# A change to a kernel

A Trainium2 kernel in raw Bass. Each change is traced through the code before it is run; then its result is given, and at the end why.

## The inputs

From the reference program:

~~~python
kernel_name = 'mk_flamingo_gated_d2_seqx_r8_593f73'
~~~

The reference program's inputs, by name, type and shape:

~~~text
x: float32 [16, 128, 128]
ctx_1024: float32 [16, 77, 128]
fside_BxS2_0: float32 [16, 77]
g_xattn: float32 [2]
g_ffn: float32 [2]
L0_xattn_W_out: float32 [128, 128]
L0_xattn_b_out: float32 [128]
L0_ffn_expert_sel: float32 [16, 128]
L0_ffn_keys: float32 [16, 128, 32]
L0_ffn_values: float32 [16, 32, 128]
L0_ffn_route_scale: float32 [1]
L1_xattn_Wq: float32 [128, 1024]
L1_xattn_Wk: float32 [128, 1024]
L1_xattn_Wv: float32 [128, 1024]
L1_xattn_Wo: float32 [1024, 128]
L1_ffn_Wg: float32 [8, 128]
L1_ffn_W1: float32 [8, 128, 512]
L1_ffn_b1: float32 [8, 512]
L1_ffn_W2: float32 [8, 512, 128]
L1_ffn_b2: float32 [8, 128]
~~~

## The kernel

This version passes the check below. Parts that the changes do not touch are left out, as marked.

~~~python
from collections import namedtuple
from contextlib import ExitStack
import numpy as np
import concourse.bass as bass
from concourse import mybir
ALU = mybir.AluOpType
ACT = mybir.ActivationFunctionType
AX = mybir.AxisListType
F32 = mybir.dt.float32
F32R = mybir.dt.float32r
BF16 = mybir.dt.bfloat16
U32 = mybir.dt.uint32
P = 128
EPS = 1e-5
BIG = float(1 << 20)
def gated_layers_kernel(nc, t, out):
    NB, NQ, D = t["x"].shape[1], t["x"].shape[0], t["x"].shape[2]
    NK = t["ind"].shape[0]
    NH = t["wqT"].shape[0] * t["wqT"].shape[1] // 64
    HD = 64
    NE0 = t["selT"].shape[1]
    H0 = t["keys"].shape[1]
    ES = H0 // NE0
    TOPK0 = 4
    NE = t["wgT"].shape[1]
    HID = t["w1"].shape[2]
    MC = HID // P
    T = NB * NQ
    CAP = int(round(2 * T * 1.05 / NE))
    ST = -(-CAP // P)
    TAIL = CAP - (ST - 1) * P
    HALF = CAP // 2
    RW = D + 4
    HCUT = [0, 5, 10, 16]
    GB = 4
    GN = GB * NK
    assert NQ == D == P and NH == 16 and CAP % 2 == 0
    ctx = ExitStack()
    with ctx:
        def sb(name, shape, dt=F32):
            return ctx.enter_context(nc.sbuf_tensor(name, shape, dt))
        def sem(name):
            return ctx.enter_context(nc.semaphore(name))
        x_sb = sb("x_sb", [P, NB, D])
        res = sb("res", [P, NB, D])
        G = sb("G", [P, NB, NH * NK])
        ctxT = sb("ctxT", [P, NB * NK])
        ctx_split = sb("ctx_split", [P, 2, NB * NK], F32R)
        wv_hi = sb("wv_hi", [P, NH * HD], F32R)
        wv_lo = sb("wv_lo", [P, NH * HD], F32R)
        m_hi = sb("m_hi", [P, NH * P], F32R)
        m_lo = sb("m_lo", [P, NH * P], F32R)
        stage = sb("stage", [P, 4, NH * HD])
# ... lines 54 to 56 left out
        vals = sb("vals", [P, H0 // P, D])
        wo = sb("wo", [P, NH * HD // P, D])
# ... lines 59 to 62 left out
        gates = sb("gates", [P, 5])
        tg = sb("tg", [P, 4])
        valg = sb("valg", [P, 1])
        ident = sb("ident", [P, P])
        ones_bf = sb("ones_bf", [P, P], BF16)
        before = sb("before", [P, P], BF16)
# ... lines 69 to 131 left out
        def over_g(n):
            a = cut[0]
            cut[0] += n
            assert cut[0] <= NB * NH * NK
            return g_flat[:, a:a + n]
# ... lines 137 to 142 left out
        YS = ((0, 2), (2, ST - 1), (ST - 1, ST))
# ... lines 144 to 147 left out
        banks = [ctx.enter_context(nc.psum_tensor(f"bank{n}", [P, 512], F32)) for n in range(8)]
        B0, B1, B2, B3, B4, B5, B6, B7 = banks
        slots_dram = nc.dram_tensor("slots", [NE * CAP, RW], F32, kind="Internal").ap()
        names = """ld_m ld_ctx ld_gates ld_wv ld_x ld_w ld_b2 consts tanh_ready xb_ready m_mm m_hi_ready m_lo_ready
        ctx_split wv_hi_ready wv_split g_mm g_act g_dve scaled
        st0 st1 st2 st3 mv0 mv1 mv2 mv3 ve0 ve1 ve2 ve3 rs0 rs1 rs2 rs3 xn0 xn1 xn2 xn3
        xn0_t xn1_t xn2_t xn3_t xnT0 xnT1 xnT2 xnT3
        ctA_ready s0_mm nm0_ready p0_ready v0_mm v0_ready ri0_ready p0_t p0T_ready o0_mm x1_ready
# ... lines 156 to 164 left out
        S = namedtuple("Semaphores", names)(*[sem(n) for n in names])
        block = ctx.enter_context(nc.Block())
        LAG = 5
        Batches = namedtuple("Batches", "i l n0 n1 n2 n3 n4")
        def at(eng, s, n):
            if not isinstance(n, int) or n > 0:
                eng.wait_ge(s, n)
        def own_wait(eng):
            eng.wait_ge(S.consts, 1)
        def pipeline(eng, step):
            def batches(i):
                if not isinstance(i, int):
                    return Batches(i, *[i - k for k in range(LAG + 1)])
                return Batches(i, *[i - k if 0 <= i - k < NB else None for k in range(LAG + 1)])
            for i in range(LAG + 1):
                step(batches(i))
            with eng.Fori(LAG + 2, NB + 1) as i:
                step(batches(i - 1))
            for i in range(NB, NB + LAG):
                step(batches(i))
        def bank_read(pe, n, *readings):
            for s, per, nth, place, ago in readings:
                b = n.i - 1 - place - ago
                if not isinstance(b, int) or 0 <= b < NB:
                    pe.wait_ge(s, per * b + nth)
                    return
        def cols(n, w):
            return bass.ds(n * w, w) if not isinstance(n, int) else slice(n * w, n * w + w)
        def one(n):
            return bass.ds(n, 1) if not isinstance(n, int) else slice(n, n + 1)
        def row_of(tensor, n):
            return tensor[:, one(n), :].rearrange("p o d -> p (o d)")
        @block.sync
        def _(sp):
            sp.dma_start(stage[:, 0, :], t["wqT"].rearrange("p m d -> p (m d)")).then_inc(S.ld_m, 16)
            sp.dma_start(stage[:, 1, :], t["wkT"].rearrange("p m d -> p (m d)")).then_inc(S.ld_m, 16)
            sp.dma_start(ctxT[:, :], t["ctxT"]).then_inc(S.ld_ctx, 16)
            sp.dma_start(x_sb[:, :, :], t["x"]).then_inc(S.ld_x, 16)
            for g, at_g in ((t["g_xattn"], 0), (t["g_ffn"], 2), (t["rscale"], 4)):
                n = g.shape[1]
                sp.dma_start(gates[:, at_g:at_g + n], g.broadcast_to([P, n])).then_inc(S.ld_gates, 16)
            sp.dma_start(bout[:, :], t["bout"].broadcast_to([P, D])).then_inc(S.ld_gates, 16)
            sp.dma_start(stage[:, 2, :], t["wv"]).then_inc(S.ld_wv, 16)
# ... lines 208 to 219 left out
            def step(n):
                if n.n0 is not None:
                    at(sp, S.s0_mm, n.n0)
                    at(sp, S.v0_mm, n.n0)
                    sp.dma_start(ctA[:, :], t["ctxT"][:, cols(n.n0, NK)]).then_inc(S.ctA_ready, 16)
                if n.n2 is not None:
                    at(sp, S.v1_mm, 2 * n.n2)
                    sp.dma_start(ctD[:, :, :].bitcast(F32), ctx_split[:, :, cols(n.n2, NK)].bitcast(F32)).then_inc(S.ctD_ready, 16)
                if n.n4 is not None:
                    sp.wait_ge(S.x3_ready, n.n4 + 1)
                    sp.dma_start(out[cols(n.n4, P), :], row_of(res, n.n4)).then_inc(S.out_rows, 16)
            sp.wait_ge(S.ctx_split, 2)
            pipeline(sp, step)
            def load(e, n):
                at(sp, S.xeT_mm, e - 1)
                at(sp, S.tok_conv, e - 1)
                if isinstance(e, int):
                    lo = slice(e * CAP, e * CAP + (ST - 1) * P)
                    hi = slice(e * CAP + (ST - 1) * P, (e + 1) * CAP)
                else:
                    lo = bass.ds(e * CAP, (ST - 1) * P)
                    hi = bass.ds(e * CAP + (ST - 1) * P, TAIL)
                sp.dma_start(xe[n][:, 0:ST - 1, :],
                             slots_dram[lo, :].rearrange("(s p) c -> p s c", p=P)).then_inc((S.xe_load0, S.xe_load1)[n], 16)
                sp.dma_start(xe[n][0:TAIL, ST - 1, :], slots_dram[hi, :]).then_inc((S.xe_load0, S.xe_load1)[n], 16)
            def weights(e, n):
                at(sp, S.y_mm, 3 * (e - 1))
                sp.dma_start(w1_sb[n], t["w1"][one(e), :, :].rearrange("o p h -> p (o h)")).then_inc((S.w_load0, S.w_load1)[n], 16)
                sp.dma_start(w2_sb[n], t["w2"][one(e), :, :, :].rearrange("o p m d -> p (o m) d")).then_inc((S.w_load0, S.w_load1)[n], 16)
# ... lines 249 to 265 left out
        def _(pool):
# ... lines 267 to 283 left out
            pool.affine_select(out=before[:, :], in_=ones_bf[:, :], compare_op=ALU.is_gt, fill=0.0, base=0,
                               pattern=[[1, P]], channel_multiplier=-1).then_inc(S.consts, 1)
            pool.wait_ge(S.tanh_ready, 1)
            pool.tensor_scalar(bout[:, :], bout[:, :], tg[:, 0:1], None, ALU.mult).then_inc(S.xb_ready, 1)
            pool.wait_ge(S.xb_ready, 1)
            pool.wait_ge(S.ld_x, 16)
            pool.tensor_tensor(res[:, :, :], x_sb[:, :, :], bout[:, None, :].broadcast_to([P, NB, D]),
                               ALU.add).then_inc(S.xb_ready, 1)
            pool.wait_ge(S.mv0, 1)
            pool.tensor_tensor(ve0[:, :], mv0[:, :, 1], eps[:, :].broadcast_to([P, NB]), ALU.add).then_inc(S.ve0, 1)
            pool.wait_ge(S.ve0, 1)
            pool.tensor_tensor(rs0[:, :], ve0[:, :], mhalf[:, :].broadcast_to([P, NB]), ALU.pow).then_inc(S.rs0, 1)
            pool.tensor_tensor(valg[:, :], tg[:, 2:3], gates[:, 4:5], ALU.mult).then_inc(S.scaled, 1)
            pool.wait_ge(S.scaled, 1)
            pool.wait_ge(S.ld_w, 16 * 8)
            pool.tensor_scalar(vals[:, :, :], vals[:, :, :], valg[:, :], None, ALU.mult).then_inc(S.scaled, 1)
            pool.wait_ge(S.ld_wv, 16)
            pool.tensor_copy(wv_hi[:, :], stage[:, 2, :]).then_inc(S.wv_hi_ready, 1)
            pool.wait_ge(S.wv_hi_ready, 1)
            pool.tensor_tensor(wv_lo[:, :], stage[:, 2, :], wv_hi[:, :].bitcast(F32), ALU.subtract).then_inc(S.wv_split, 1)
            pool.tensor_scalar(wo[:, :, :], wo[:, :, :], tg[:, 1:2], None, ALU.mult).then_inc(S.scaled, 1)
            def rstd(k, n):
                at(pool, [S.xn0, S.xn1, S.xn2, S.xn3][k], n)
                pool.wait_ge([S.ve0, S.ve1, S.ve2, S.ve3][k], n + 1)
                pool.tensor_tensor(rs[k][:, :], ve[k][:, :], mhalf[:, :], ALU.pow).then_inc([S.rs0, S.rs1, S.rs2, S.rs3][k], 1)
            def var_eps(k, n):
                pool.wait_ge([S.mv0, S.mv1, S.mv2, S.mv3][k], n + 1)
                pool.tensor_tensor(ve[k][:, :], mv[k][:, 1:2], eps[:, :], ALU.add).then_inc([S.ve0, S.ve1, S.ve2, S.ve3][k], 1)
            def step(n):
                if n.n2 is not None:
                    at(pool, S.v1_ready, 2 * n.n2)
                    pool.tensor_copy(indD[:, :], ind[:, one(n.n2)]).then_inc(S.indD_ready, 1)
                if n.n1 is not None:
                    var_eps(2, n.n1)
                if n.n4 is not None:
                    at(pool, S.sc0_done, 16 * n.n4)
                    at(pool, S.sc1_done, 16 * n.n4)
                    pool.tensor_copy(rows[:, :, D:D + 1], token[:, one(n.n4)][:, None, :].broadcast_to([P, 2, 1])).then_inc(S.tok_ready, 1)
                if n.n1 is not None:
                    rstd(2, n.n1)
                if n.n2 is not None:
                    pool.wait_ge(S.ri1_ready, n.n2 + 1)
                    at(pool, S.p1_t, 4 * n.n2)
                    pool.tensor_tensor(p1n[:, :, :], p1[:, :, :], ri1[:, :, None].broadcast_to([P, NH, NK]),
                                       ALU.mult).then_inc(S.p1n_ready, 1)
                if n.n0 is not None:
                    var_eps(1, n.n0)
                    rstd(1, n.n0)
                if n.n4 is not None:
                    k = 1 + n.n4
                    pool.wait_ge(S.pos_ready, k)
                    pool.wait_ge(S.carry_ready, k)
                    at(pool, S.sidx_ready, n.n4)
                    pool.tensor_tensor(slot[:, :, :], pos[:, :, :], sgn[:, :, :], ALU.mult).then_inc(S.slot_a, 1)
                    pool.wait_ge(S.slot_a, k + 1)
                    pool.tensor_tensor(pos[:, 1, :], pos[:, 1, :], carry[:, 0, :], ALU.add).then_inc(S.slot_c, 1)
                    pool.tensor_tensor(slot[:, :, :], slot[:, :, :], slot0[:, :, :], ALU.add).then_inc(S.slot_b, 1)
                    own_wait(pool)
                    pool.wait_ge(S.slot_c, k)
                    pool.tensor_scalar(over[:, :, :], pos[:, :, :], float(CAP), BIG, ALU.is_ge, ALU.mult).then_inc(S.slot_d, 1)
                    pool.wait_ge(S.slot_b, k)
                    pool.wait_ge(S.slot_d, k)
                    pool.tensor_tensor(slot[:, :, :], slot[:, :, :], over[:, :, :], ALU.add).then_inc(S.slot_e, 1)
                    pool.wait_ge(S.slot_e, k)
                    pool.tensor_tensor(slot[:, :, :], slot[:, :, :], oh[:, :, :], ALU.mult).then_inc(S.slot_f, 1)
                    own_wait(pool)
                    pool.wait_ge(S.sidx_ready, k)
                    pool.wait_ge(S.cw_ready, k)
                    pool.wait_ge(S.tok_ready, k)
                    if isinstance(n.n4, int) and n.n4 == 0:
                        pool.wait_ge(S.init_rows, 32 * NE)
                    for c, done in ((0, S.sc0_done), (1, S.sc1_done)):
                        pool.indirect_dma_start(slots_dram, bass.IndirectOffsetOnAxis(ap=sidx[:, c:c + 1], axis=0),
                                                rows[:, c, :], None, bounds_check=NE * CAP - 1,
                                                oob_is_err=False).then_inc(done, 16)
                if n.n3 is not None:
                    var_eps(3, n.n3)
                    rstd(3, n.n3)
# ... lines 362 to 364 left out
            def bias(e, n):
                at(pool, S.h_ready, 2 * MC * (e - 1))
                pool.tensor_copy(b1e[n][:, :], b1[:, cols(e, MC)]).then_inc(S.b1_ready, 1)
# ... lines 368 to 392 left out
        def _(pe):
# ... lines 394 to 401 left out
            pe.wait_ge(S.m_lo_ready, 8)
            pe.wait_ge(S.ctx_split, 2)
            def g_group(g):
                for h in range(NH):
                    k = NH // 2 * g + h // 2
                    at(pe, S.g_act if h % 2 == 0 else S.g_dve, k - 3)
                    c = cols(g, GN)
                    w = slice(P * h, P * h + P)
                    dst = banks[h % 8][:, 0:GN]
                    pe.matmul(dst, m_hi[:, w], ctx_split[:, 0, c], start=True, stop=False)
                    pe.matmul(dst, m_hi[:, w], ctx_split[:, 1, c], start=False, stop=False)
                    pe.matmul(dst, m_lo[:, w], ctx_split[:, 0, c], start=False, stop=True).then_inc(S.g_mm, 1)
            g_group(0)
            with pe.Fori(1, NB // GB) as g:
                g_group(g)
            pe.wait_ge(S.g_act, NB // GB * NH // 2)
            pe.wait_ge(S.g_dve, NB // GB * NH // 2)
            pe.wait_ge(S.scaled, 3)
            pe.wait_ge(S.wv_split, 1)
            pe.wait_ge(S.consts, 1)
            pe.wait_ge(S.ld_w, 16 * 8)
            def context(bank, heads):
                for h in heads:
                    mm = pe.matmul(bank[HD * (h % 2):HD * (h % 2) + HD, P * (h // 2 % 4):P * (h // 2 % 4) + P],
                                   v1[:, HD * h:HD * h + HD], p1T[:, P * h:P * h + P], start=True, stop=True)
                return mm
            def values(j, bank):
                c = slice(512 * j, 512 * j + 512)
                pe.matmul(bank[0:NK, :], ctD[:, 0, :], wv_hi[:, c], start=True, stop=False)
                pe.matmul(bank[0:NK, :], ctD[:, 0, :], wv_lo[:, c], start=False, stop=False)
                pe.matmul(bank[0:NK, :], ctD[:, 1, :], wv_hi[:, c], start=False, stop=True).then_inc(S.v1_mm, 1)
            def scores(j, n, bank):
                a, b = HCUT[j] * NK, HCUT[j + 1] * NK
                pe.matmul(bank[:, 0:b - a], xnT[2][:, :], row_of(G, n)[:, a:b], start=True, stop=True).then_inc(S.s1_mm, 1)
            def probs_t(j, bank):
                for h in range(4 * j, 4 * j + 4):
                    mm = pe.transpose(bank[0:NK, P * (h % 4):P * (h % 4) + P], p1n[:, h, :], ident[:, :])
                mm.then_inc(S.p1_t, 1)
            def step(n):
                if n.n0 is not None:
                    pe.wait_ge(S.xn0, n.n0 + 1)
                    at(pe, S.hw_ready, n.n0)
                    pe.transpose(B1[:, 0:P], xn[0][:, :], ident[:, :]).then_inc(S.xn0_t, 1)
                if n.n3 is not None:
                    pe.wait_ge(S.v1_ready, 2 * n.n3 + 2)
                    pe.wait_ge(S.p1T_act, 2 * n.n3 + 2)
                    context(B5, range(8, 12))
                if n.n0 is not None:
                    pe.wait_ge(S.ctA_ready, 16 * n.n0 + 16)
                    at(pe, S.x2_ready, n.n0)
                    pe.matmul(B0[0:NK, 0:D], ctA[:, :], woutT[:, :], start=True, stop=True).then_inc(S.v0_mm, 1)
                    pe.wait_ge(S.xnT0, n.n0 + 1)
                    pe.matmul(B1[:, 0:NK], xnT[0][:, :], ctA[:, :], start=True, stop=True).then_inc(S.s0_mm, 1)
                if n.n2 is not None:
                    pe.wait_ge(S.ctD_ready, 16 * n.n2 + 16)
                    bank_read(pe, n, (S.x3_ready, 1, 1, 3, 1), (S.p1_exp, 3, 1, 1, 1), (S.v1_ready, 2, 1, 2, 1))
                    values(0, B2)
# ... lines 459 to 462 left out
                if n.n0 is not None:
                    pe.wait_ge(S.v0_ready, n.n0 + 1)
                    pe.wait_ge(S.p0_ready, n.n0 + 1)
                    pe.transpose(B0[0:NK, 0:P], p0[:, :], ident[:, :]).then_inc(S.p0_t, 1)
                if n.n3 is not None:
                    pe.wait_ge(S.p1T_dve, 2 * n.n3 + 2)
                    context(B5, range(12, 16)).then_inc(S.pv_mm, 1)
                if n.n4 is not None:
                    pe.wait_ge(S.xnT3, n.n4 + 1)
                    pe.matmul(B3[:, 0:NE], xnT[3][:, :], wgT[:, :], start=True, stop=True).then_inc(S.rg_mm, 1)
                if n.n0 is not None:
                    pe.wait_ge(S.p0T_ready, n.n0 + 1)
                    pe.matmul(B0[:, 0:D], p0T[:, :], v0[:, :], start=True, stop=True).then_inc(S.o0_mm, 1)
                if n.n1 is not None:
                    pe.wait_ge(S.xn2, n.n1 + 1)
                    bank_read(pe, n, (S.p0_ready, 1, 1, 0, 0), (S.hw_ready, 1, 1, 0, 1), (S.carry_ready, 1, 1, 4, 1),
                              (S.xnT2, 1, 1, 1, 1))
# ... lines 480 to 483 left out
                if n.n1 is not None:
                    pe.wait_ge(S.xnT2, n.n1 + 1)
                    bank_read(pe, n, (S.v1_ready, 2, 1, 2, 0), (S.x3_ready, 1, 1, 3, 1), (S.p1_exp, 3, 1, 1, 1))
                    scores(0, n.n1, B2)
# ... lines 488 to 493 left out
                if n.n4 is not None:
# ... lines 495 to 498 left out
                    pe.matmul(B1[:, 0:2 * NE], before[:, :], ohf, start=True, stop=True)
                    pe.matmul(B1[:, 2 * NE:4 * NE], ones_bf[:, :], ohf, start=True, stop=True).then_inc(S.pos_mm, 1)
                if n.n0 is not None:
                    pe.wait_ge(S.xn1, n.n0 + 1)
                    pe.transpose(B0[:, 0:P], xn[1][:, :], ident[:, :]).then_inc(S.xn1_t, 1)
                if n.n2 is not None:
                    bank_read(pe, n, (S.p1T_dve, 2, 2, 2, 1))
                    probs_t(1, B6)
                if n.n0 is not None:
                    pe.wait_ge(S.xnT1, n.n0 + 1)
                    pe.matmul(B0[:, 0:NE0], xnT[1][:, :], selT[:, :], start=True, stop=True).then_inc(S.r0_mm, 1)
                    bank_read(pe, n, (S.carry_ready, 1, 1, 4, 0), (S.xnT2, 1, 1, 1, 0), (S.p0_ready, 1, 1, 0, 0))
                    pe.matmul(B1[:, :], xnT[1][:, :], keys[:, :], start=True, stop=True).then_inc(S.h0_mm, 1)
                if n.n1 is not None:
                    bank_read(pe, n, (S.v1_ready, 2, 2, 2, 0), (S.p1_exp, 3, 3, 1, 1))
                    scores(2, n.n1, B4)
                if n.n2 is not None:
# ... lines 516 to 522 left out
                if n.n3 is not None:
                    pe.wait_ge(S.cT_act, n.n3 + 1)
                    bank_read(pe, n, (S.p1_exp, 3, 1, 1, 0), (S.v1_ready, 2, 1, 2, 0), (S.x3_ready, 1, 1, 3, 1))
                    for m in range(4):
# ... lines 527 to 529 left out
                    for m in range(H0 // P):
                        mm = pe.transpose(B0[:, P * m:P * m + P], hw[:, P * m:P * m + P], ident[:, :])
                    mm.then_inc(S.hw_t, 1)
                if n.n3 is not None:
                    pe.wait_ge(S.cT_dve, n.n3 + 1)
                    for m in range(4, 8):
                        mm = pe.matmul(B2[:, 0:D], cT[:, m, :], wo[:, m, :], start=False, stop=m == 7)
                    mm.then_inc(S.o1_mm, 1)
                if n.n0 is not None:
                    pe.wait_ge(S.hwT_ready, n.n0 + 1)
                    for m in range(H0 // P):
                        mm = pe.matmul(B0[:, 0:D], hwT[:, P * m:P * m + P], vals[:, m, :], start=m == 0, stop=m == H0 // P - 1)
                    mm.then_inc(S.y0_mm, 1)
                if n.n2 is not None:
                    pe.wait_ge(S.p1T_act, 2 * n.n2 + 1)
                    context(B3, range(0, 4)).then_inc(S.pv_mm, 1)
            pipeline(pe, step)
            def columns(e, n):
                pe.wait_ge((S.xe_load0, S.xe_load1)[n], 16 * (e - n) + 32)
                at(pe, S.xeT_act, e)
                at(pe, S.xeT_dve, e)
                at(pe, S.yb_ready, 3 * (e - 1))
                for s in range(ST):
                    k = P if s < ST - 1 else TAIL
                    mm = pe.transpose(banks[s // 4][:, P * (s % 4):P * (s % 4) + k], xe[n][0:k, s, 0:D], ident[0:k, 0:k])
                mm.then_inc(S.xeT_mm, 1)
            def hidden(e, n):
                pe.wait_ge((S.w_load0, S.w_load1)[n], 16 * (e - n) + 32)
                pe.wait_ge(S.xeT_act, e + 1)
                pe.wait_ge(S.xeT_dve, e + 1)
                for m in range(MC):
                    for j in range(2):
                        k = 2 * m + j
                        at(pe, S.h_ready, 2 * MC * e + k - 3)
                        pe.matmul(banks[2 + k % 4][:, 0:HALF], w1_sb[n][:, P * m:P * m + P],
                                  xeT[n][:, HALF * j:HALF * j + HALF], start=True, stop=True).then_inc(S.h_mm, 1)
# ... lines 566 to 578 left out
            def expert(e, n):
                columns(e + 1, 1 - n)
                y_rows(e, n)
                hidden(e + 1, 1 - n)
# ... lines 583 to 590 left out
        def _(act):
            for q in range(4):
                act.wait_ge(S.m_mm, q + 1)
                for o in range(2):
                    dst = m_hi[:, :].rearrange("p (h d) -> p h d", d=P)[:, 4 * q + o:4 * q + o + 3:2, :]
                    act.copy(dst, banks[q + 4 * o][:, 0:2 * P].rearrange("p (h d) -> p h d", d=P)).then_inc(S.m_hi_ready, 1)
            act.wait_ge(S.ld_gates, 16 * 4)
            act.activation(tg[:, :], gates[:, 0:4], ACT.Tanh, bias=0.0).then_inc(S.tanh_ready, 1)
            def g_group(g):
                for h in range(0, NH, 2):
                    act.wait_ge(S.g_mm, NH * g + h + 1)
                    dst = G[:, cols(g, GB), NK * h:NK * h + NK]
                    act.copy(dst, banks[h % 8][:, 0:GN].rearrange("p (b k) -> p b k", k=NK)).then_inc(S.g_act, 1)
            g_group(0)
            with act.Fori(1, NB // GB) as g:
                g_group(g)
            def step(n):
                if n.n0 is not None:
                    act.wait_ge(S.xn0_t, n.n0 + 1)
                    at(act, S.s0_mm, n.n0)
                    act.mul(xnT[0][:, :], B1[:, 0:P], float(D) ** -0.5).then_inc(S.xnT0, 1)
                if n.n3 is not None:
                    act.wait_ge(S.pv_mm, 2 * n.n3 + 1)
                    at(act, S.o1_mm, n.n3)
                    act.copy(cT[:, 0:4, :], B3[:, :].rearrange("p (m q) -> p m q", q=NQ)).then_inc(S.cT_act, 1)
                if n.n0 is not None:
                    act.wait_ge(S.v0_mm, n.n0 + 1)
                    at(act, S.o0_mm, n.n0)
                    act.activation(v0[:, :], B0[0:NK, 0:D], ACT.Copy, scale=tg[0:NK, 0:1]).then_inc(S.v0_ready, 1)
                    act.wait_ge(S.nm0_ready, n.n0 + 1)
                    at(act, S.p0_t, n.n0)
                    at(act, S.ri0_ready, n.n0)
                    act.activation(p0[:, :], B1[:, 0:NK], ACT.Exp, bias=nm0[:, :], accum_out=sum0[:, :]).then_inc(S.p0_ready, 1)
                if n.n4 is not None:
                    act.wait_ge(S.xn3_t, n.n4 + 1)
                    act.copy(xnT[3][:, :], B3[:, 0:P]).then_inc(S.xnT3, 1)
                if n.n0 is not None:
                    act.wait_ge(S.p0_t, n.n0 + 1)
                    act.copy(p0T[:, :], B0[0:NK, 0:P]).then_inc(S.p0T_ready, 1)
                if n.n2 is not None:
                    act.wait_ge(S.v1_mm, 2 * n.n2 + 1)
                    act.wait_ge(S.indD_ready, n.n2 + 1)
                    at(act, S.pv_mm, 2 * n.n2 - 1 if not isinstance(n.n2, int) or n.n2 > 0 else 0)
                    act.activation(v1[:, 0:512], B2[0:NK, :], ACT.Copy, scale=indD[:, :]).then_inc(S.v1_ready, 1)
                if n.n1 is not None:
                    act.wait_ge(S.xn2_t, n.n1 + 1)
                    at(act, S.s1_mm, 3 * n.n1)
                    act.mul(xnT[2][:, :], B1[:, 0:P], float(HD) ** -0.5).then_inc(S.xnT2, 1)
# ... lines 639 to 643 left out
                if n.n2 is not None:
                    act.wait_ge(S.v1_mm, 2 * n.n2 + 2)
                    at(act, S.pv_mm, 2 * n.n2)
                    act.activation(v1[:, 512:1024], B4[0:NK, :], ACT.Copy, scale=indD[:, :]).then_inc(S.v1_ready, 1)
                if n.n0 is not None:
                    act.wait_ge(S.xn1_t, n.n0 + 1)
                    at(act, S.h0_mm, n.n0)
                    act.copy(xnT[1][:, :], B0[:, 0:P]).then_inc(S.xnT1, 1)
                    act.wait_ge(S.r0_mm, n.n0 + 1)
                    at(act, S.er1_ready, n.n0)
                    act.activation(er[:, :], B0[:, 0:NE0], ACT.Exp, bias=0.0, scale=-1.0).then_inc(S.er_ready, 1)
                def softmax_exp(j, bank):
                    act.wait_ge(S.nm1_ready, 3 * n.n1 + 1 + j)
                    if j == 0:
                        at(act, S.p1n_ready, n.n1)
                    for h in range(HCUT[j], HCUT[j + 1]):
                        c = NK * (h - HCUT[j])
                        last = act.activation(p1[:, h, :], bank[:, c:c + NK], ACT.Exp, bias=nm1[:, h:h + 1],
                                              accum_out=sum1[:, h:h + 1])
                    last.then_inc(S.p1_exp, 1)
# ... lines 664 to 666 left out
                if n.n2 is not None:
                    act.wait_ge(S.p1_t, 4 * n.n2 + 1)
                    at(act, S.pv_mm, 2 * n.n2 - 1 if not isinstance(n.n2, int) or n.n2 > 0 else 0)
                    act.copy(p1T[:, 0:512], B5[0:NK, :]).then_inc(S.p1T_act, 1)
                    act.wait_ge(S.p1_t, 4 * n.n2 + 3)
                    at(act, S.pv_mm, 2 * n.n2)
                    act.copy(p1T[:, 1024:1536], B7[0:NK, :]).then_inc(S.p1T_act, 1)
                if n.n0 is not None:
                    act.wait_ge(S.hw_t, n.n0 + 1)
                    at(act, S.y0_mm, n.n0)
                    act.copy(hwT[:, :], B0[:, :]).then_inc(S.hwT_ready, 1)
                if n.n1 is not None:
                    softmax_exp(2, B4)
            pipeline(act, step)
            act.activation(eps_gelu[:, :], eps[:, :], ACT.Gelu, bias=0.0)
            def expert(e, n):
                act.wait_ge(S.xeT_mm, e + 1)
                act.copy(xeT[n][:, 0:512], banks[0][:, :]).then_inc(S.xeT_act, 1)
                for m in range(MC):
                    for j in range(2):
                        k = 2 * m + j
                        act.wait_ge(S.h_mm, 2 * MC * e + k + 1)
                        at(act, S.y_mm, 3 * (e - 1))
                        act.wait_ge(S.b1_ready, e + 1)
                        act.activation(hT[n][:, m, HALF * j:HALF * j + HALF], banks[2 + k % 4][:, 0:HALF], ACT.Gelu,
                                       bias=b1e[n][:, m:m + 1]).then_inc(S.h_ready, 1)
# ... lines 693 to 698 left out
        def _(dve):
# ... lines 700 to 711 left out
            def g_group(g, with_stats=False):
                for h in range(1, NH, 2):
                    if with_stats:
                        for b in (h - 1, h):
                            own_wait(dve)
                            dve.wait_ge(S.ld_x, 16)
                            dve.bn_stats(st0[:, b, :], x_sb[:, b, :]).then_inc(S.st0, 1)
                    dve.wait_ge(S.g_mm, NH * g + h + 1)
                    dst = G[:, cols(g, GB), NK * h:NK * h + NK]
                    dve.tensor_copy(dst, banks[h % 8][:, 0:GN].rearrange("p (b k) -> p b k", k=NK)).then_inc(S.g_dve, 1)
            g_group(0, True)
            for b in range(NB):
                own_wait(dve)
                dve.wait_ge(S.st0, b + 1)
                last = dve.bn_aggr(mv0[:, b, :], st0[:, b, :])
            last.then_inc(S.mv0, 1)
            with dve.Fori(1, NB // GB) as g:
                g_group(g)
            dve.wait_ge(S.xb_ready, 2)
            dve.wait_ge(S.rs0, 1)
            def stats(k, n, ready):
                own_wait(dve)
                dve.wait_ge(ready, n + 1)
                dve.bn_stats(st[k][:, :], row_of(res, n)).then_inc([S.st0, S.st1, S.st2, S.st3][k], 1)
            def mean_var(k, n):
                own_wait(dve)
                dve.wait_ge([S.st0, S.st1, S.st2, S.st3][k], n + 1)
                at(dve, [S.ve0, S.ve1, S.ve2, S.ve3][k], n)
                dve.bn_aggr(mv[k][:, :], st[k][:, :]).then_inc([S.mv0, S.mv1, S.mv2, S.mv3][k], 1)
            def normed(k, n, dst, reader):
                dve.wait_ge([S.rs0, S.rs1, S.rs2, S.rs3][k], n + 1)
                at(dve, reader, n)
                dve.tensor_scalar(dst, row_of(res, n), mv[k][:, 0:1], rs[k][:, :], ALU.subtract,
                                  ALU.mult).then_inc([S.xn0, S.xn1, S.xn2, S.xn3][k], 1)
            def row_max(j, n, bank):
                nh = HCUT[j + 1] - HCUT[j]
                dve.wait_ge(S.s1_mm, 3 * n + 1 + j)
                at(dve, S.p1_exp, 3 * n - 2 + j if not isinstance(n, int) or n > 0 else 0)
                dve.tensor_reduce(nm1[:, HCUT[j]:HCUT[j + 1]], bank[:, 0:nh * NK].rearrange("p (h k) -> p h k", k=NK), AX.X,
                                  ALU.max, negate=True).then_inc(S.nm1_ready, 1)
            def step(n):
                if n.n2 is not None:
                    dve.wait_ge(S.p1_exp, 3 * n.n2 + 3)
                    at(dve, S.p1n_ready, n.n2)
                    dve.reciprocal(ri1[:, :], sum1[:, :]).then_inc(S.ri1_ready, 1)
                if n.n4 is not None:
# ... lines 758 to 761 left out
                    x3 = res[:, one(n.n4), :].broadcast_to([P, 2, D])
                    dve.tensor_scalar(rows[:, :, 0:D], x3, mv[3][:, 0:1], rs[3][:, :], ALU.subtract, ALU.mult).then_inc(S.xn3, 1)
                if n.n0 is not None:
                    dve.wait_ge(S.s0_mm, n.n0 + 1)
# ... lines 766 to 835 left out
                if n.n0 is not None:
# ... lines 837 to 859 left out
                    dve.scalar_tensor_tensor(out=hw[:, :].rearrange("p (e s) -> p e s", s=ES),
                                             in0=B1[:, :].rearrange("p (e s) -> p e s", s=ES), scalar=0.0,
                                             in1=w0[:, :, None].broadcast_to([P, NE0, ES]), op0=ALU.max,
                                             op1=ALU.mult).then_inc(S.hw_ready, 1)
                if n.n1 is not None:
                    row_max(2, n.n1, B4)
                if n.n2 is not None:
                    dve.wait_ge(S.p1_t, 4 * n.n2 + 4)
                    at(dve, S.pv_mm, 2 * n.n2)
                    dve.tensor_copy(p1T[:, 1536:2048], B6[0:NK, :]).then_inc(S.p1T_dve, 1)
                if n.n3 is not None:
                    dve.wait_ge(S.o1_mm, n.n3 + 1)
                    dve.tensor_tensor(row_of(res, n.n3), B2[:, 0:D], row_of(res, n.n3), ALU.add).then_inc(S.x3_ready, 1)
                    stats(3, n.n3, S.x3_ready)
                    mean_var(3, n.n3)
                if n.n0 is not None:
                    dve.wait_ge(S.y0_mm, n.n0 + 1)
                    dve.tensor_tensor(row_of(res, n.n0), B0[:, 0:D], row_of(res, n.n0), ALU.add).then_inc(S.x2_ready, 1)
                    stats(2, n.n0, S.x2_ready)
                    mean_var(2, n.n0)
            pipeline(dve, step)
            dve.wait_ge(S.ld_b2, 16)
            def slots_in(e, n):
                dve.wait_ge(S.xeT_mm, e + 1)
                dve.tensor_copy(xeT[n][:, 512:CAP], banks[1][:, 0:TAIL]).then_inc(S.xeT_dve, 1)
                at(dve, S.add_done, 16 * ST * (e - 1))
                dve.tensor_copy(tok_u[n][:, 0:ST - 1], xe[n][:, 0:ST - 1, D])
                dve.tensor_copy(tok_u[n][0:TAIL, ST - 1:ST], xe[n][0:TAIL, ST - 1, D:D + 1])
                dve.tensor_copy(gate_e[n][:, 0:ST - 1, :], xe[n][:, 0:ST - 1, D + 1:D + 2])
                dve.tensor_copy(gate_e[n][0:TAIL, ST - 1, :], xe[n][0:TAIL, ST - 1, D + 1:D + 2]).then_inc(S.tok_conv, 1)
            def rows_out(e, n):
                for j, (a, b) in enumerate(YS):
                    k = P if j < 2 else TAIL
                    yj = ye[n][0:k, a:b, :]
                    dve.wait_ge(S.y_mm, 3 * e + 1 + j)
                    dve.tensor_tensor(yj, (banks[6], banks[7], banks[1])[j][0:k, 0:D * (b - a)].rearrange("p (s d) -> p s d", d=D),
                                      b2[0:k, one(e), :].broadcast_to([k, b - a, D]), ALU.add).then_inc(S.yb_ready, 1)
                    if j > 0:
                        dve.wait_ge(S.tok_conv, e + 1)
                        dve.wait_ge(S.yb_ready, 3 * e + 1 + j)
                        dve.tensor_tensor(yj, yj, gate_e[n][0:k, a:b, :].broadcast_to([k, b - a, D]),
                                          ALU.mult).then_inc((S.yw1_ready, S.yw2_ready)[j - 1], 1)
# ... lines 902 to 910 left out
def kernel(x, ctx_1024, fside_BxS2_0, g_xattn, g_ffn, L0_xattn_W_out, L0_xattn_b_out, L0_ffn_expert_sel, L0_ffn_keys,
# ... lines 912 to 916 left out
    NB, NQ, D = x.shape
    E, _, H = L1_ffn_W1.shape
# ... lines 919 to 943 left out
    for name, a in lay.items():
        arrays[f"in_{name}"] = np.ascontiguousarray(a)
        t[name] = nc.dram_tensor(f"in_{name}", a.shape, mybir.dt.from_np(a.dtype), kind="ExternalInput").ap()
    pad = -(-int(round(2 * NB * NQ * 1.05 / E)) // P) * P
    out = nc.dram_tensor("out", (NB * NQ + pad, D), F32, kind="ExternalOutput").ap()
# ... lines 949 to 952 left out
~~~

## The check

Each version is built for the chip and then run in the instruction-level simulator with its race detector on. The run must end, and the outputs must be finite and agree with the reference within bounds. A version can fail by a data race, a semaphore race, a deadlock, NaN or inf, wrong values, a read of memory that it has not written, or a refusal by the build. The simulator fills memory that was never written with NaN and refuses most reads of bytes that still belong to an earlier tile.

## Change 1, to the kernel above

~~~diff
--- before.py
+++ after.py
@@ -34,6 +34,9 @@
     HCUT = [0, 5, 10, 16]
     GB = 4
     GN = GB * NK
+    G_FIRST = 1
+    G_FILL = {1: (2, 2, 9, 2, 7, 2, 0), 2: (2, 1, 7, 2, 8, 2, 2)}
+    assert sum(map(sum, G_FILL.values())) == (NB // GB - G_FIRST) * NH
     assert NQ == D == P and NH == 16 and CAP % 2 == 0
     ctx = ExitStack()
     with ctx:
@@ -149,7 +152,7 @@
         B0, B1, B2, B3, B4, B5, B6, B7 = banks
         slots_dram = nc.dram_tensor("slots", [NE * CAP, RW], F32, kind="Internal").ap()
         names = """ld_m ld_ctx ld_gates ld_wv ld_x ld_w ld_b2 consts tanh_ready xb_ready m_mm m_hi_ready m_lo_ready
-        ctx_split wv_hi_ready wv_split g_mm g_act g_dve scaled
+        ctx_split wv_hi_ready wv_split g_mm g_act g_dve gf_mm gf_act scaled
         st0 st1 st2 st3 mv0 mv1 mv2 mv3 ve0 ve1 ve2 ve3 rs0 rs1 rs2 rs3 xn0 xn1 xn2 xn3
         xn0_t xn1_t xn2_t xn3_t xnT0 xnT1 xnT2 xnT3
         ctA_ready s0_mm nm0_ready p0_ready v0_mm v0_ready ri0_ready p0_t p0T_ready o0_mm x1_ready
@@ -188,6 +191,12 @@
                 if not isinstance(b, int) or 0 <= b < NB:
                     pe.wait_ge(s, per * b + nth)
                     return
+        def g_products(n, place):
+            counts = [G_FILL[i][p] for i in G_FILL for p in range(len(G_FILL[i]))]
+            if n.l is None or not isinstance(n.i, int) or n.i not in G_FILL:
+                return range(0)
+            k = len(G_FILL[1]) * (n.i - 1) + place
+            return range(sum(counts[:k]), sum(counts[:k + 1]))
         def cols(n, w):
             return bass.ds(n * w, w) if not isinstance(n, int) else slice(n * w, n * w + w)
         def one(n):
@@ -412,10 +421,10 @@
                     pe.matmul(dst, m_hi[:, w], ctx_split[:, 1, c], start=False, stop=False)
                     pe.matmul(dst, m_lo[:, w], ctx_split[:, 0, c], start=False, stop=True).then_inc(S.g_mm, 1)
             g_group(0)
-            with pe.Fori(1, NB // GB) as g:
+            for g in range(1, G_FIRST):
                 g_group(g)
-            pe.wait_ge(S.g_act, NB // GB * NH // 2)
-            pe.wait_ge(S.g_dve, NB // GB * NH // 2)
+            pe.wait_ge(S.g_act, G_FIRST * NH // 2)
+            pe.wait_ge(S.g_dve, G_FIRST * NH // 2)
             pe.wait_ge(S.scaled, 3)
             pe.wait_ge(S.wv_split, 1)
             pe.wait_ge(S.consts, 1)
@@ -437,7 +446,19 @@
                 for h in range(4 * j, 4 * j + 4):
                     mm = pe.transpose(bank[0:NK, P * (h % 4):P * (h % 4) + P], p1n[:, h, :], ident[:, :])
                 mm.then_inc(S.p1_t, 1)
+            def g_fill(n, place):
+                for q in g_products(n, place):
+                    g, hh = G_FIRST + q // NH, q % NH
+                    at(pe, S.gf_act, q - 2)
+                    c = cols(g, GN)
+                    w = slice(P * hh, P * hh + P)
+                    dst = banks[5 + q % 3][:, 0:GN]
+                    pe.matmul(dst, m_hi[:, w], ctx_split[:, 0, c], start=True, stop=False)
+                    pe.matmul(dst, m_hi[:, w], ctx_split[:, 1, c], start=False, stop=False)
+                    pe.matmul(dst, m_lo[:, w], ctx_split[:, 0, c], start=False, stop=True).then_inc(S.gf_mm, 1)
             def step(n):
+                if isinstance(n.i, int) and n.i == 3:
+                    pe.wait_ge(S.gf_act, (NB // GB - G_FIRST) * NH)
                 if n.n0 is not None:
                     pe.wait_ge(S.xn0, n.n0 + 1)
                     at(pe, S.hw_ready, n.n0)
@@ -452,6 +473,7 @@
                     pe.matmul(B0[0:NK, 0:D], ctA[:, :], woutT[:, :], start=True, stop=True).then_inc(S.v0_mm, 1)
                     pe.wait_ge(S.xnT0, n.n0 + 1)
                     pe.matmul(B1[:, 0:NK], xnT[0][:, :], ctA[:, :], start=True, stop=True).then_inc(S.s0_mm, 1)
+                g_fill(n, 0)
                 if n.n2 is not None:
                     pe.wait_ge(S.ctD_ready, 16 * n.n2 + 16)
                     bank_read(pe, n, (S.x3_ready, 1, 1, 3, 1), (S.p1_exp, 3, 1, 1, 1), (S.v1_ready, 2, 1, 2, 1))
@@ -464,6 +486,7 @@
                     pe.wait_ge(S.v0_ready, n.n0 + 1)
                     pe.wait_ge(S.p0_ready, n.n0 + 1)
                     pe.transpose(B0[0:NK, 0:P], p0[:, :], ident[:, :]).then_inc(S.p0_t, 1)
+                g_fill(n, 1)
                 if n.n3 is not None:
                     pe.wait_ge(S.p1T_dve, 2 * n.n3 + 2)
                     context(B5, range(12, 16)).then_inc(S.pv_mm, 1)
@@ -473,6 +496,7 @@
                 if n.n0 is not None:
                     pe.wait_ge(S.p0T_ready, n.n0 + 1)
                     pe.matmul(B0[:, 0:D], p0T[:, :], v0[:, :], start=True, stop=True).then_inc(S.o0_mm, 1)
+                g_fill(n, 2)
                 if n.n1 is not None:
                     pe.wait_ge(S.xn2, n.n1 + 1)
                     bank_read(pe, n, (S.p0_ready, 1, 1, 0, 0), (S.hw_ready, 1, 1, 0, 1), (S.carry_ready, 1, 1, 4, 1),
@@ -501,6 +525,7 @@
                 if n.n0 is not None:
                     pe.wait_ge(S.xn1, n.n0 + 1)
                     pe.transpose(B0[:, 0:P], xn[1][:, :], ident[:, :]).then_inc(S.xn1_t, 1)
+                g_fill(n, 3)
                 if n.n2 is not None:
                     bank_read(pe, n, (S.p1T_dve, 2, 2, 2, 1))
                     probs_t(1, B6)
@@ -509,6 +534,7 @@
                     pe.matmul(B0[:, 0:NE0], xnT[1][:, :], selT[:, :], start=True, stop=True).then_inc(S.r0_mm, 1)
                     bank_read(pe, n, (S.carry_ready, 1, 1, 4, 0), (S.xnT2, 1, 1, 1, 0), (S.p0_ready, 1, 1, 0, 0))
                     pe.matmul(B1[:, :], xnT[1][:, :], keys[:, :], start=True, stop=True).then_inc(S.h0_mm, 1)
+                g_fill(n, 4)
                 if n.n1 is not None:
                     bank_read(pe, n, (S.v1_ready, 2, 2, 2, 0), (S.p1_exp, 3, 3, 1, 1))
                     scores(2, n.n1, B4)
@@ -530,6 +556,7 @@
                     for m in range(H0 // P):
                         mm = pe.transpose(B0[:, P * m:P * m + P], hw[:, P * m:P * m + P], ident[:, :])
                     mm.then_inc(S.hw_t, 1)
+                g_fill(n, 5)
                 if n.n3 is not None:
                     pe.wait_ge(S.cT_dve, n.n3 + 1)
                     for m in range(4, 8):
@@ -540,6 +567,7 @@
                     for m in range(H0 // P):
                         mm = pe.matmul(B0[:, 0:D], hwT[:, P * m:P * m + P], vals[:, m, :], start=m == 0, stop=m == H0 // P - 1)
                     mm.then_inc(S.y0_mm, 1)
+                g_fill(n, 6)
                 if n.n2 is not None:
                     pe.wait_ge(S.p1T_act, 2 * n.n2 + 1)
                     context(B3, range(0, 4)).then_inc(S.pv_mm, 1)
@@ -602,8 +630,14 @@
                     dst = G[:, cols(g, GB), NK * h:NK * h + NK]
                     act.copy(dst, banks[h % 8][:, 0:GN].rearrange("p (b k) -> p b k", k=NK)).then_inc(S.g_act, 1)
             g_group(0)
-            with act.Fori(1, NB // GB) as g:
+            for g in range(1, G_FIRST):
                 g_group(g)
+            def g_fill(n, place):
+                for q in g_products(n, place):
+                    g, hh = G_FIRST + q // NH, q % NH
+                    act.wait_ge(S.gf_mm, q + 1)
+                    act.copy(G[:, cols(g, GB), NK * hh:NK * hh + NK],
+                             banks[5 + q % 3][:, 0:GN].rearrange("p (b k) -> p b k", k=NK)).then_inc(S.gf_act, 1)
             def step(n):
                 if n.n0 is not None:
                     act.wait_ge(S.xn0_t, n.n0 + 1)
@@ -621,12 +655,14 @@
                     at(act, S.p0_t, n.n0)
                     at(act, S.ri0_ready, n.n0)
                     act.activation(p0[:, :], B1[:, 0:NK], ACT.Exp, bias=nm0[:, :], accum_out=sum0[:, :]).then_inc(S.p0_ready, 1)
+                g_fill(n, 0)
                 if n.n4 is not None:
                     act.wait_ge(S.xn3_t, n.n4 + 1)
                     act.copy(xnT[3][:, :], B3[:, 0:P]).then_inc(S.xnT3, 1)
                 if n.n0 is not None:
                     act.wait_ge(S.p0_t, n.n0 + 1)
                     act.copy(p0T[:, :], B0[0:NK, 0:P]).then_inc(S.p0T_ready, 1)
+                g_fill(n, 1)
                 if n.n2 is not None:
                     act.wait_ge(S.v1_mm, 2 * n.n2 + 1)
                     act.wait_ge(S.indD_ready, n.n2 + 1)
@@ -645,6 +681,7 @@
                     act.wait_ge(S.v1_mm, 2 * n.n2 + 2)
                     at(act, S.pv_mm, 2 * n.n2)
                     act.activation(v1[:, 512:1024], B4[0:NK, :], ACT.Copy, scale=indD[:, :]).then_inc(S.v1_ready, 1)
+                g_fill(n, 2)
                 if n.n0 is not None:
                     act.wait_ge(S.xn1_t, n.n0 + 1)
                     at(act, S.h0_mm, n.n0)
@@ -652,6 +689,7 @@
                     act.wait_ge(S.r0_mm, n.n0 + 1)
                     at(act, S.er1_ready, n.n0)
                     act.activation(er[:, :], B0[:, 0:NE0], ACT.Exp, bias=0.0, scale=-1.0).then_inc(S.er_ready, 1)
+                g_fill(n, 3)
                 def softmax_exp(j, bank):
                     act.wait_ge(S.nm1_ready, 3 * n.n1 + 1 + j)
                     if j == 0:
@@ -671,10 +709,13 @@
                     act.wait_ge(S.p1_t, 4 * n.n2 + 3)
                     at(act, S.pv_mm, 2 * n.n2)
                     act.copy(p1T[:, 1024:1536], B7[0:NK, :]).then_inc(S.p1T_act, 1)
+                g_fill(n, 4)
                 if n.n0 is not None:
                     act.wait_ge(S.hw_t, n.n0 + 1)
                     at(act, S.y0_mm, n.n0)
                     act.copy(hwT[:, :], B0[:, :]).then_inc(S.hwT_ready, 1)
+                g_fill(n, 5)
+                g_fill(n, 6)
                 if n.n1 is not None:
                     softmax_exp(2, B4)
             pipeline(act, step)
@@ -725,7 +766,7 @@
                 dve.wait_ge(S.st0, b + 1)
                 last = dve.bn_aggr(mv0[:, b, :], st0[:, b, :])
             last.then_inc(S.mv0, 1)
-            with dve.Fori(1, NB // GB) as g:
+            for g in range(1, G_FIRST):
                 g_group(g)
             dve.wait_ge(S.xb_ready, 2)
             dve.wait_ge(S.rs0, 1)
~~~

### Trace

1. The diff, hunk by hunk.
- Constants: `G_FIRST = 1`, `G_FILL` with seven counts for each of i = 1 and i = 2, and an assert.
- Two semaphores, `gf_mm` and `gf_act`.
- `g_products(n, place)`: turns a step and place into a range of product numbers q.
- PE prologue: groups 1 and up are removed, and the waits on `g_act` and `g_dve` are lowered.
- PE `g_fill`: writes `banks[5 + q % 3]`, reads `m_hi`, `m_lo`, `ctx_split`, waits `gf_act`, increments `gf_mm`. A wait is added at i == 3.
- Seven PE calls, places 0 to 6, inside `step`.
- ACT prologue: loop removed. ACT `g_fill`: copies banks 5 to 7 into `G`, increments `gf_act`. Seven calls in ACT `step`.
- DVE: the loop over groups is removed.

2. Counts. Row 1 is 2+2+9+2+7+2+0 = 24 and row 2 is 2+1+7+2+8+2+2 = 24, so 48 in all. The assert needs (NB/4 − 1)·16 = 48, so NB = 16. Since q runs from 0 to 47, g = 1 + q // 16 covers 1, 2, 3, and each head comes once. All of `G` is covered.

3. Which batches are live at i = 1 and 2? `Batches` has fields `i l n0 n1 n2 n3 n4`, filled with i − k for k = 0..5. At i = 1: l = 1, n0 = 0, the rest None. At i = 2: l = 2, n0 = 1, n1 = 0, the rest None. Both steps lie in the static `for i in range(LAG + 1)`, so `isinstance(n.i, int)` holds. The Fori steps are i = 6 to 15 and yield empty ranges.

4. Prologue waits. With group 0 alone, ACT makes 8 even-head copies and DVE 8 odd-head copies, and `pe.wait_ge(S.g_act, G_FIRST * NH // 2)` asks for 8, likewise for `g_dve`. Every bank is therefore drained before the pipeline's first matmul. `for g in range(1, G_FIRST)` is empty on all three engines. This is consistent.

5. Is `G` read before it is filled? `scores(j, n.n1, ...)` reads batch n1. Batches 0 to 3 are read at i = 2 to 5 and come from group 0. Batch 4 is first read at i = 6, and PE has by then passed `pe.wait_ge(S.gf_act, (NB // GB - G_FIRST) * NH)`, which is 48. No early read follows from the printed lines.

6. Bank reuse inside the fill. Product q uses bank 5 + q % 3; the previous user is q − 3, whose copy brings `gf_act` to q − 2. `at(pe, S.gf_act, q - 2)` is exactly that. ACT waits `gf_mm` ≥ q + 1 before it copies. So at most three products are outstanding beyond ACT's copies. Each start=True clears bits only in its own 2 KiB bank, as the Trainium skill's PSUM page states. The printed pipeline users of B5, B6 and B7 are under n2 or n3 and start at i = 3, behind the 48 wait. The bank of `scores(1, ...)` is in lines left out.

7. Because PE runs only three products ahead, the order of places on the two queues matters. ACT is strict FIFO, and PE matmuls start and complete in program order, so a blocked wait holds whatever follows it on that engine. Step i = 1 by hand:
- PE fill 0: q 0, 1, no wait. ACT copies them after `p0_ready`, needing only earlier PE work.
- PE fill 1, after `p0_t`: q 2, and q 3 at `gf_act` ≥ 1. ACT has copied q 0 before its `p0_t` wait.
- PE fill 2, after `o0_mm`: q 4 to 12; q 12 needs 10. ACT goes from `p0T_ready` through fill 1 to fill 2, since n1 and n2 are None and the blocks between are skipped. The two alternate freely.
- PE fill 3, after `xn1_t`: q 13, 14 need 11 and 12; ACT holds 13 after its fill 2.
- PE fill 4, after `r0_mm` and `h0_mm`: q 15 to 21. ACT's fill 3 follows `er_ready`, which needs only `r0_mm`, already issued.
- PE fill 5, after `hw_t`: q 22, 23 need 20 and 21; ACT has 22 after fill 4.
Step 1 completes with `gf_act` = 24.

8. Step i = 2, now with n1 = 0 active. PE fill 0: q 24, 25 need 22 and 23, met. PE fill 1: q 26 needs 24, met. ACT fill 0 copies 24 and 25 after `p0_ready`, and fill 1 copies 26 after `p0T_ready`, so `gf_act` = 27.

9. Step i = 2, place 2. On PE, right after `o0_mm`, comes `g_fill(n, 2)` with seven products, q 27 to 33. Only after it come the lines
`if n.n1 is not None:` / `pe.wait_ge(S.xn2, n.n1 + 1)` and the transpose that feeds `xn2_t`.
On ACT the order after fill 1 is: the n2 block (skipped), then
`act.wait_ge(S.xn2_t, n.n1 + 1)` and the `xnT2` write, then lines 639 to 643, then the second n2 block (skipped), then `g_fill(n, 2)`.
Does ACT reach its fill 2 before PE runs out of banks? PE needs `gf_act` ≥ 25, 26, 27 for q 27, 28, 29; all three pass with 27. For q 30 it needs ≥ 28, the copy of q 27, which is the first copy of ACT's place 2. ACT stands before that at `xn2_t` ≥ 1.

10. Can `xn2_t` reach 1 from elsewhere? The transpose itself is in lines 480 to 483, left out, but it reads `xn[2]` for n1 and the wait for that operand, `pe.wait_ge(S.xn2, n.n1 + 1)`, is printed after `g_fill(n, 2)`. At i = 1 n1 was None, so no earlier step produced the increment. A transpose for batch 0 ahead of its own data wait has no support in the printed code. PE waits for ACT's 28th copy, and ACT waits for PE's transpose behind that wait: a closed cycle.

11. Does timing open it? No: the numbers are fixed. Three products are the most PE can run ahead, and place 2 holds seven. At i = 1 nine passed only because ACT had no n1 block in front of its fill.

12. Remaining places in step 2, had it gone on: PE fill 3 at q 35 needs 33 against ACT's 34; fill 4 follows `r0_mm`, so ACT's fill 3 is reachable; fill 5 needs 43 against 44 copies by ACT's fill 4; fill 6 needs at most 45 with 46 copied. Those places fit; only place 2 does not.

13. Other classes. ACT reading PSUM and writing `G` in SBUF is legal, and the fill matmuls copy the form of `g_group`. Whether `m_hi`, `m_lo` or `ctx_split` bytes are reused by a left-out alias during step 1 or 2 is not printed and is not guessed at. The cycle at q = 30 is certain on every schedule, so the forecast is a hang in pipeline step 2: PE stuck on `gf_act` ≥ 28 and ACT on `xn2_t` ≥ 1.

Verdict before the run: it deadlocks (chance of passing: 3 in 100).

### Result

The version deadlocked.

~~~text
DeadlockException: Deadlock detected!
simulate(): machine quiescent with 39 timeline(s) still parked — deadlock:
  core 0 I-1037: parked on SemWait { wait: SyncWait { sync_type: semaphore, id: 120, ant_name: Some("gf_act"), wait_mode: sem_ge_imm, wait_value: Some(28), wait_reg: None }, receive_overhead_ns: 29 }
  core 0 I-2275: parked on SemWait { wait: SyncWait { sync_type: semaphore, id: 144, ant_name: Some("xn2_t"), wait_mode: sem_ge_imm, wait_value: Some(1), wait_reg: None }, receive_overhead_ns: 8 }
~~~

## Trying a fix

Trace steps 9 and 10 found it: PE is parked on `gf_act` ≥ 28 for q 30, ACT on `xn2_t` ≥ 1. ACT must make its place 2 copies before the `xn2_t` wait, matching PE's order. That keeps PE's fill place and every count.

~~~diff
--- before.py
+++ after.py
@@ -669,4 +669,5 @@
                     at(act, S.pv_mm, 2 * n.n2 - 1 if not isinstance(n.n2, int) or n.n2 > 0 else 0)
                     act.activation(v1[:, 0:512], B2[0:NK, :], ACT.Copy, scale=indD[:, :]).then_inc(S.v1_ready, 1)
+                g_fill(n, 2)
                 if n.n1 is not None:
                     act.wait_ge(S.xn2_t, n.n1 + 1)
@@ -682,5 +683,4 @@
                     at(act, S.pv_mm, 2 * n.n2)
                     act.activation(v1[:, 512:1024], B4[0:NK, :], ACT.Copy, scale=indD[:, :]).then_inc(S.v1_ready, 1)
-                g_fill(n, 2)
                 if n.n0 is not None:
                     act.wait_ge(S.xn1_t, n.n0 + 1)
~~~

After `p0T_ready`, both engines now alternate through q 27 to 33 with no other wait between them, and only then meet at `xn2_t`. Place 4 needs ACT to pass two softmax parts first; their score matmuls likely precede it on PE, the second in left-out lines. Places 5 and 6 fit. The main risk is a left-out alias of `m_hi`, `m_lo` or `ctx_split`, or another user of banks 5 to 7, which the hang could have hidden. Chance of passing: 80 in 100.

The patched version passed the check.

The run confirms that the moved call opens the cycle and that no second fault was hidden; the patched version was not run on a chip. The patch cures the fault and drops no part of the change. In step 2, ACT's `xnT2` write now also follows the seven copies of place 2. The forecast's "Place 4 needs ACT to pass two softmax parts first" rests on left-out lines: the only printed call is `softmax_exp(2, B4)`, which follows place 6.

## Why change 1 failed

The deciding rule is in the code: two in-order programs each wait for a later instruction of the other. The Trainium skill gives ACT a strict FIFO and keeps matmuls in order, so a chip would hang too (not run). Before the change, the products of the later groups ran in loops of their own, ahead of the pipeline, where ACT had no `xn2_t` wait among its copies.

The trace in hindsight. The forecast was right, and steps 9 and 10 decided it. Step 10 rested partly on the left-out transpose; the parked `xn2_t` wait and the passing patched version support it.

Step 12's "Those places fit; only place 2 does not" was right, but its argument for place 4 was short. There q 39 needs `gf_act` ≥ 37, while ACT's fill 3 leaves 36, so "ACT's fill 3 is reachable" does not suffice. ACT's fill 4 is needed, behind left-out lines. The patched version keeps eight products there and passed, so the place does fit. The run also showed no aliasing fault of the kind that step 13 left open.

To carry over. When work is interleaved into two engines' in-order programs with a bounded number of banks, check each product that reuses a bank, even in a place with few products: the consumer must reach the copy that frees the bank without waiting on that product or on anything that the producer issues after it.
